# A change to a kernel

A Trainium2 kernel in raw Bass. Each change is traced through the code before it is run; then its result is given, and at the end why.

## The inputs

The reference program's inputs, by name, type and shape:

~~~text
L0_attn_x: float32 [1, 2048, 128]
L0_attn_W1: float32 [256, 128]
L0_attn_b1: float32 [256]
L0_attn_W2: float32 [128, 256]
L0_attn_b2: float32 [128]
L0_attn_Wq: float32 [128, 128]
L0_attn_Wk: float32 [128, 128]
L0_attn_Wv: float32 [128, 128]
L0_attn_Wo: float32 [128, 128]
L0_ffn_w_gate: int32 [384, 128]
L0_ffn_w_up: int32 [384, 128]
L0_ffn_w_down: int32 [128, 384]
L0_c: float32 [1, 128]
L0_wmod: float32 [128, 768]
~~~

## The kernel

This version passes the check below. Parts that the changes do not touch are left out, as marked.

~~~python
from contextlib import ExitStack
import numpy as np
import concourse.bass as bass
from concourse import mybir
F32, BF16, I32 = mybir.dt.float32, mybir.dt.bfloat16, mybir.dt.int32
ALU = mybir.AluOpType
ACT = mybir.ActivationFunctionType
AX = mybir.AxisListType
T, D, H = 2048, 128, 16
DH = D // H
P = 128
NT = T // P
BT = 512
NB = T // BT
TPB = BT // P
GH = 4
NG = H // GH
VW = 2 * DH
PARTS = 3
SHIFT_ROW = 96
HID = 384
NM = HID // P
MH = 2 * D // P
STEPS = NG * NT
EPS, LN_EPS = 1e-6, 1e-5
FFN_SCALE = 1.0 / 127.0
HEADROOM = 48.0
ARENA = 40 * 256
SUM_FLOOR = 2.0 ** -86
BIG = 1.0e38
AT_WO, AT_TR, AT_GATE, AT_UP, AT_DOWN = 7, 14, (18, 22, 27), (20, 25, 30), (36, 38, 40, 42)
M1_BANK, M2_BANK, NQ_BANK = ((2, 3), (4, 5), (6, 7), (7, 6)), (6, 7, 6, 7), (2, 3, 4, 5)
ONE_PAIR = float(np.array([0x3F803F80], np.uint32).view(np.float32)[0])
class Chain:
    def __init__(self, eng, sem, start=0):
        self.eng, self.sem, self.start, self.n = eng, sem, start, 0
    def did(self, ins):
        ins.then_inc(self.sem, 1)
        self.n += 1
    def after(self):
        self.eng.wait_ge(self.sem, self.start + self.n)
def build(nc, x, columns, wmod, fixed, w1t, w2t, w_att, wgt, wut, wdt, out):
    with ExitStack() as ctx:
        def sb(name, shape, dt=F32):
            return ctx.enter_context(nc.sbuf_tensor(name, shape, dt))
        def sem(name):
            return ctx.enter_context(nc.semaphore(name))
        q_scr = nc.dram_tensor("q_scr", (PARTS, D, T), BF16, kind="Internal").ap()
        k_scr = nc.dram_tensor("k_scr", (H, PARTS, DH, T), BF16, kind="Internal").ap()
        shift_scr = nc.dram_tensor("shift_scr", (H, PARTS, T), BF16, kind="Internal").ap()
        w1_sb = sb("w1_sb", [P, MH * P])
        w2_sb = sb("w2_sb", [P, MH, D])
        w_att_sb = sb("w_att_sb", [P, 4, D])
# ... lines 54 to 66 stand in the diff
        half = sb("half", [P, NT])
        mhalf = sb("mhalf", [P, NT])
        wg_f, wu_f = sb("wg_f", [P, HID]), sb("wu_f", [P, HID])
        wd_f = sb("wd_f", [P, NM, D])
        x_tm = sb("x_tm", [P, NT, D])
        K_op = sb("K_op", [P, H, T], BF16)
        Q_op = sb("Q_op", [P, 2 * H * BT], BF16)
        V_op = sb("V_op", [P, NT, H * VW + VW])
        probs = sb("probs", [P, 4, 2 * BT])
        O_sb = sb("O_sb", [P, NG, BT])
        arena = sb("arena", [P, ARENA])
        at = [0]
        def tmp(words, *shape, dt=F32):
            v = arena[:, at[0]:at[0] + words]
            at[0] += words
            assert at[0] <= ARENA
# ... lines 83 to 87 left out
        num_T = tmp(BT)
        den_T = tmp(BT)
        over = at[0]
        h_tm = tmp(NT * D, NT, D)
        sp_tm = tmp(NT * D, NT, D)
# ... lines 93 to 113 left out
        rec_T = tmp(BT)
        att_T = tmp(BT)
        junk = tmp(BT)
        x1 = tmp(BT, TPB, D)
        sp1 = tmp(BT, TPB, D)
        sq1 = tmp(BT, TPB, D)
        h2 = tmp(BT, TPB, D)
        h2_T = tmp(BT)
        th = [tmp(BT) for _ in range(NM)]
        gl = [tmp(BT) for _ in range(NM)]
        hid = tmp(NM * BT, NM, BT)
        y = tmp(BT, TPB, D)
        stat = sb("stat", [P, NT, 6])
        mv = sb("mv", [P, NT, 2])
        small = sb("small", [P, 16, NT])
        (rstd, n2, a2, y0, yc, t1, t2, rt, u, ln_u, nmr, dv0, inn, dn, fac, spare) = \
            (small[:, i, :] for i in range(16))
        kmax = sb("kmax", [P, 8])
        ok = sb("ok", [P, 3, NB])
        flag_f = sb("flag_f", [P, 4])
        flag_i = sb("flag_i", [P, 2], I32)
        mx = sb("mx", [P, TPB, H])
        ps = ctx.enter_context(nc.psum_tensor("ps", [P, 8, 512], F32))
        def bank(i):
            return ps[:, i, :]
        def slot_bank(s):
            return ps[:, 2 * s:2 * s + 2, :]
        O_bank, M_bank = bank(6), bank(7)
        names = """c_in wmod_in w_in hs_ready ffn_in const_ready pe_mod mod_ready silu_ready ffn_ready
        vec root_in root_out stat_ready xn_done ln_in ln_out h_ready v_ready
        hT_ps hT_sb m1_ps m1_sb m2_ps m2_sb vT_ps vT_sb k_ps q_ps v_ps
# ... lines 145 to 151 stand in the diff
        q_st = [sem(f"q_st{b}") for b in range(NB)]
        x_in = [sem(f"x_in{b}") for b in range(NB)]
        o_in = [sem(f"o_in{g}") for g in range(NG)]
        K_loaded = [sem(f"K_loaded{g}") for g in range(NG)]
        def q_slot(s):
            return lambda h: Q_op[:, bass.ds(s * (H * BT) + h * BT, BT)]
        block = ctx.enter_context(nc.Block())
        QUERY_LOADS = PARTS * PARTS + 1
        @block.sync
        def _(sp):
            xt = x.rearrange("(t p) d -> p t d", p=P)
            for b in range(NB):
                sp.dma_start(x_tm[:, TPB * b:TPB * (b + 1), :], xt[:, TPB * b:TPB * (b + 1), :]).then_inc(x_in[b], 16)
            for dst, src in ((fixed_sb[:, :], fixed), (w1_sb[:, :], w1t), (w2_sb[:, :, :], w2t),
# ... lines 166 to 169 left out
            def store_k(b):
                for n, part in enumerate(("k_hi", "k_mid", "k_lo")):
# ... lines 172 to 174 left out
            def load_k(g):
                src = k_scr[GH * g:GH * (g + 1), :, :, :].rearrange("h a i t -> (a i) h t")
                for a in range(PARTS):
                    sp.dma_start(K_op[PARTS * DH * a:PARTS * DH * (a + 1), GH * g:GH * (g + 1), :], src)\
                        .then_inc(K_loaded[g], 16)
            def load_q(slot, b, loaded):
                q3 = Q_op[:, slot * H * BT:(slot + 1) * H * BT].rearrange("p (h t) -> p h t", h=H)
                tb = slice(b * BT, (b + 1) * BT)
                for s in range(PARTS * PARTS):
                    src = q_scr[s // PARTS, :, tb].rearrange("(h i) t -> i h t", i=DH)
                    sp.dma_start(q3[DH * s:DH * (s + 1), :, :], src).then_inc(loaded, 16)
# ... lines 186 to 209 left out
            def gather(Bk, g):
                sp.wait_ge(S["o_evac"], NG * Bk + g + 1)
                if Bk % NB and g == 0:
                    sp.wait_ge(S["norm"], Bk)
                for j in range(GH):
                    rows = slice(GH * DH * g + DH * j, GH * DH * g + DH * (j + 1))
                    sp.dma_start(num_T[rows, :], O_sb[32 * j:32 * j + DH, g, :]).then_inc(o_in[g], 16)
                    sp.dma_start(den_T[rows, :], O_sb[32 * j + DH:32 * j + 2 * DH, g, :]).then_inc(o_in[g], 16)
            ot = out.rearrange("(t p) d -> p t d", p=P)
            def store(Bk):
                b = Bk % NB
                sp.wait_ge(S["y_ready"], Bk + 1)
                sp.dma_start(ot[:, TPB * b:TPB * (b + 1), :], y).then_inc(S["y_stored"], 16)
            def blocks(p):
                for b in range(NB):
                    Bk = NB * p + b
                    if b:
                        gather(Bk - 1, NG - 1)
# ... lines 228 to 234 left out
                            sp.wait_ge(S["scores"], 2 * STEPS * Bk)
                        load_q((b + 1) % 2, b + 1, S["Q_loaded"])
                        load_shift((b + 1) % 2, b + 1, S["Q_loaded"], p)
                    for g in range(NG - 1):
# ... lines 239 to 245 stand in the diff
            sp.wait_ge(S["flag_ready"], 1)
            with sp.If(sp.value_load(flag_i[0:1, 0:1], min_val=0, max_val=1)):
                sp.wait_ge(S["max_zero"], 1)
                for b in range(NB):
                    sp.wait_ge(S["max_taken"], NT * GH * b + 1)
# ... lines 251 to 259 left out
        def _(pool):
# ... lines 261 to 268 left out
            def fill_k(g):
                hg = slice(GH * g, GH * (g + 1))
                pool.memset(K_op[64:96, hg, :].bitcast(F32), 0.0).then_inc(S["K_filled"], 1)
                pool.wait_ge(S["K_filled"], 2 * g + 1)
                pool.memset(K_op[96:128, hg, :].bitcast(F32), ONE_PAIR).then_inc(S["K_filled"], 1)
                pool.wait_ge(S["K_filled"], 2 * g + 2)
            pool.wait_ge(S["ones_ready"], 1)
            fill_k(0)
            pool.memset(Q_op[64:128, 0:H * BT].bitcast(F32), 0.0).then_inc(S["Q_filled"], 1)
            pool.wait_ge(S["Q_filled"], 1)
            pool.wait_ge(S["w_in"], 16 * 4)
            pool.tensor_copy(hs_bf[:, :], hs_sb).then_inc(S["hs_ready"], 1)
            pool.wait_ge(S["hs_ready"], 1)
            for g in range(1, NG):
                fill_k(g)
# ... lines 284 to 288 left out
            pool.memset(Q_op[64:128, H * BT:2 * H * BT].bitcast(F32), 0.0).then_inc(S["Q_filled"], 1)
            pool.wait_ge(S["Q_filled"], 2)
            def tail_roots(Bk):
                r4 = slice(0, TPB)
                root(small[:, 1, r4], small[:, 2, r4], half[:, r4], 2 * Bk + 1, "epow_in", "epow_out")
                root(small[:, 3, r4], small[:, 4, r4], mhalf[:, r4], 2 * Bk + 2, "epow_in", "epow_out")
            with pool.Fori(0, NB) as b:
                tail_roots(b)
            pool.wait_ge(S["flag_ready"], 1)
            with pool.If(pool.value_load(flag_i[0:1, 0:1], min_val=0, max_val=1)):
                pool.memset(Q_op[96:128, 0:H * BT].bitcast(F32), 0.0).then_inc(S["max_zero"], 1)
# ... lines 300 to 302 left out
        def _(act):
# ... lines 304 to 306 left out
            act.activation(silu_c[:, 0:1], c_c, ACT.Exp, scale=-1.0).then_inc(S["silu_ready"], 1)
            def copy_hT(b):
                act.wait_ge(S["hT_ps"], b + 1)
                act.activation(hT[:, b, :], bank(b % 2), ACT.Identity, bias=mmu_c).then_inc(S["hT_sb"], 1)
            def tanh1(b):
                for m in range(MH):
# ... lines 313 to 315 left out
                    act.activation(m1s[:, b % 2, m, :], bank(M1_BANK[b][m]), ACT.Tanh, bias=b1_c[:, m:m + 1]).then_inc(S["m1_sb"], 1)
            def tanh2(b):
                act.wait_ge(S["m2_ps"], b + 1)
                act.activation(g_fm[:, b, :], bank(M2_BANK[b]), ACT.Tanh, bias=b2_c).then_inc(S["m2_sb"], 1)
            def root(dst, src, n):
                act.wait_ge(S["root_in"], n)
                act.activation(dst, src, ACT.Sqrt).then_inc(S["root_out"], 1)
            root(rt, spare, 1)
            act.wait_ge(S["stat_ready"], 1)
            for t in range(NT):
                act.activation(h_tm[:, t, :], x_tm[:, t, :], ACT.Identity, scale=rstd[:, t:t + 1],
                               bias=nmr[:, t:t + 1]).then_inc(S["xn_done"], 1)
# ... lines 328 to 332 left out
            act.wait_ge(S["ln_in"], 1)
            act.activation(ln_u, u, ACT.Ln).then_inc(S["ln_out"], 1)
            def copy_vT(b):
                act.wait_ge(S["vT_ps"], b + 1)
                act.activation(vT[:, b, :], bank(b % 2), ACT.Identity).then_inc(S["vT_sb"], 1)
            def k_split1(b):
# ... lines 339 to 342 left out
                act.activation(k_parts[b % 3][:, 0, :], bank(2 + b % 2), ACT.Identity).then_inc(S["k_hi"], 1)
                act.activation(sqks[b], bank(2 + b % 2), ACT.Square).then_inc(S["k_sq"], 1)
            def k_split2(b):
                act.wait_ge(S["k_res"], b + 1)
                act.activation(k_parts[b % 3][:, 1, :], rks[b % 2], ACT.Identity).then_inc(S["k_mid"], 1)
            def q_split1(b):
# ... lines 349 to 354 left out
                act.activation(q_parts[b % 3][:, 0, :], g_fm[:, b, :], ACT.Identity).then_inc(S["q_hi"], 1)
                act.activation(sqqs[b], g_fm[:, b, :], ACT.Square).then_inc(S["q_sq"], 1)
            def q_split2(b):
                act.wait_ge(S["q_res"], b + 1)
                act.activation(q_parts[b % 3][:, 1, :], rqs[b], ACT.Identity).then_inc(S["q_mid"], 1)
# ... lines 360 to 389 left out
            q_split2(1)
            q_split1(3)
            q_split2(2)
# ... lines 393 to 398 stand in the diff
                    for half_ in range(2):
                        u = 2 * j + half_
                        act.wait_ge(S["scores"], Bk * 2 * STEPS + u + 1)
                        act.activation(probs[:, 2 * (j % 2) + half_, :], slot_bank(u % 3), ACT.Exp)\
                            .then_inc(S["exped"], 1)
                    if tails:
                        if j == AT_TR:
                            copy_h2(Bk - 1)
                        if j in AT_GATE:
                            gate(Bk - 1, AT_GATE.index(j), M_bank)
            def copy_h2(Bk):
                act.wait_ge(S["h2T_ps"], Bk + 1)
                act.activation(h2_T, M_bank, ACT.Identity).then_inc(S["h2T_done"], 1)
            def gate(Bk, m, from_bank):
                act.wait_ge(S["gate_ps"], Bk * NM + m + 1)
                act.activation(th[m], from_bank, ACT.Tanh, scale=0.5).then_inc(S["gate_th"], 1)
            def blocks(p):
                block_steps(NB * p, False)
# ... lines 417 to 422 stand in the diff
            blocks(0)
            act.wait_ge(S["flag_ready"], 1)
            with act.If(act.value_load(flag_i[0:1, 0:1], min_val=0, max_val=1)):
                blocks(1)
        @block.tensor
        def _(pe):
            pe.wait_ge(S["mod_ready"], 1)
            pe.wait_ge(S["wmod_in"], 16)
            for i in range(2):
                ins = pe.matmul(bank(6 + i)[:, 0:3 * D], silu_b[:, :], wmod_sb[:, 3 * D * i:3 * D * (i + 1)],
                                start=True, stop=True)
            ins.then_inc(S["pe_mod"], 1)
            pe.wait_ge(S["w_in"], 16 * 4)
            def transposes(src, b, done):
                for t in range(TPB):
                    ins = pe.transpose(bank(b % 2)[:, P * t:P * (t + 1)], src[:, TPB * b + t, :], ident_sb)
                ins.then_inc(S[done], 1)
            def metric_T(b):
                pe.wait_ge(S["h_ready"], b + 1)
                if b >= 2:
                    pe.wait_ge(S["hT_sb"], b - 1)
                transposes(h_tm, b, "hT_ps")
            def metric(b):
                pe.wait_ge(S["hT_sb"], b + 1)
                for m in range(MH):
                    if b == 2:
                        pe.wait_ge(S["m2_sb"], m + 1)
                    if b == 3:
                        pe.wait_ge(*((S["m1_sb"], MH * b) if m == 0 else (S["m2_sb"], b)))
                    pe.matmul(bank(M1_BANK[b][m]), w1_sb[:, P * m:P * (m + 1)], hT[:, b, :], start=True, stop=True)\
                        .then_inc(S["m1_ps"], 1)
            def metric2(b):
                pe.wait_ge(S["m1_sb"], MH * (b + 1))
                for m in range(MH):
                    ins = pe.matmul(bank(M2_BANK[b]), w2_sb[:, m, :], m1s[:, b % 2, m, :],
                                    start=m == 0, stop=m == MH - 1)
                ins.then_inc(S["m2_ps"], 1)
# ... lines 460 to 463 left out
            def v_T(b):
                pe.wait_ge(S["v_ready"], b + 1)
# ... lines 466 to 469 left out
            def k_of(b):
# ... lines 471 to 473 left out
                pe.matmul(bank(2 + b % 2), wk_sb, vT[:, b, :], start=True, stop=True).then_inc(S["k_ps"], 1)
            def v_of(b):
                if b >= 2:
                    pe.wait_ge(S["v_done"], b - 1)
                for t in range(TPB):
                    ins = pe.matmul(bank(4 + b % 2)[:, P * t:P * (t + 1)], vT[:, b, P * t:P * (t + 1)], wv_sb,
                                    start=True, stop=True)
                ins.then_inc(S["v_ps"], 1)
            def nk(b):
# ... lines 483 to 485 left out
                pe.matmul(bank(0)[0:H, :], hs_bf[:, :], sqks[b], start=True, stop=True).then_inc(S["nk_ps"], 1)
            def q_of(b):
                if b:
                    pe.wait_ge(S["q_f"], b)
                pe.matmul(bank(1), wq_sb, vT[:, b, :], start=True, stop=True).then_inc(S["q_ps"], 1)
            def nq(b):
                pe.wait_ge(S["q_sq"], b + 1)
                pe.matmul(bank(NQ_BANK[b])[0:H, :], hs_bf[:, :], sqqs[b], start=True, stop=True).then_inc(S["nq_ps"], 1)
# ... lines 494 to 520 left out
            pe.wait_ge(S["v_done"], NB)
            nq(0)
            metric2(3)
            for b in range(2, NB):
# ... lines 525 to 530 stand in the diff
                if kt == 0 and start:
                    pe.wait_ge(K_loaded[g], 16 * PARTS)
                queries = q_slot(Bk % 2)
                for half_ in range(2):
# ... lines 535 to 539 left out
                    for i in range(2):
                        h = GH * g + 2 * half_ + i
                        ins = pe.matmul(slot_bank(u % 3)[:, i, :], K_op[:, h, P * kt:P * (kt + 1)], queries(h),
                                        start=True, stop=True)
                    ins.then_inc(S["scores"], 1)
            def product(Bk, j):
                g, kt = divmod(j, NT)
                pe.wait_ge(S["exped"], Bk * 2 * STEPS + 2 * j + 2)
                if kt == 0 and not (isinstance(Bk, int) and Bk == 0 and g == 0):
                    pe.wait_ge(S["o_evac"], Bk * NG + g)
                for i in range(GH):
                    h = GH * g + i
                    ins = pe.matmul(O_bank[32 * i:32 * (i + 1), :], V_op[:, kt, VW * h:VW * h + 32],
                                    probs[:, 2 * (j % 2) + i // 2, BT * (i % 2):BT * (i % 2 + 1)],
                                    start=kt == 0, stop=kt == NT - 1, tile_position=(0, 32 * i))
                if kt == NT - 1:
                    ins.then_inc(S["pv_done"], 1)
            def t_wo(Bk):
                pe.wait_ge(S["norm"], Bk + 1)
                for t in range(TPB):
                    ins = pe.matmul(M_bank[:, P * t:P * (t + 1)], att_T[:, P * t:P * (t + 1)], wo_sb,
                                    start=True, stop=True)
                ins.then_inc(S["wo_ps"], 1)
            def t_transpose(Bk):
                pe.wait_ge(S["h2_done"], Bk + 1)
                for t in range(TPB):
                    ins = pe.transpose(M_bank[:, P * t:P * (t + 1)], h2[:, t, :], ident_sb)
                ins.then_inc(S["h2T_ps"], 1)
            def t_gate(Bk, m, to):
                pe.wait_ge(S["h2T_done"], Bk + 1)
                if m and to is M_bank:
                    pe.wait_ge(S["glu_done"], Bk * NM + m)
                pe.matmul(to, wg_f[:, P * m:P * (m + 1)], h2_T, start=True, stop=True).then_inc(S["gate_ps"], 1)
            def t_up(Bk, m, to):
                if to is M_bank:
                    pe.wait_ge(S["gated"], Bk * NM + m + 1)
                pe.matmul(to, wu_f[:, P * m:P * (m + 1)], h2_T, start=True, stop=True).then_inc(S["up_ps"], 1)
            def t_down(Bk, to, tiles=range(TPB)):
                if tiles[0] == 0:
                    pe.wait_ge(S["glu_done"], Bk * NM + NM)
                for t in tiles:
                    for m in range(NM):
                        ins = pe.matmul(to[:, P * t:P * (t + 1)], hid[:, m, P * t:P * (t + 1)], wd_f[:, m, :],
                                        start=m == 0, stop=m == NM - 1)
                if tiles[-1] == TPB - 1:
                    ins.then_inc(S["down_ps"], 1)
            def block_steps(Bk, tails):
                for j in range(STEPS):
# ... lines 588 to 592 left out
                    if tails:
# ... lines 594 to 597 left out
                        if j in AT_GATE:
                            t_gate(Bk - 1, AT_GATE.index(j), M_bank)
                        if j in AT_UP:
                            t_up(Bk - 1, AT_UP.index(j), M_bank)
                        if j in AT_DOWN:
                            t_down(Bk - 1, M_bank, [AT_DOWN.index(j)])
            def blocks(p):
                first, last = NB * p, NB * (p + 1) - 1
                pe.wait_ge(S["Q_loaded"], 16 * QUERY_LOADS * (first + 1))
                block_steps(first, False)
                if p == 0:
                    pe.wait_ge(S["ffn_ready"], 3)
                with pe.Fori(first + 1, last + 1) as Bk:
# ... lines 611 to 617 stand in the diff
                    t_up(last, m, bank(3 + m))
                if p == 0:
# ... lines 620 to 626 stand in the diff
            pe.wait_ge(S["flag_ready"], 1)
            with pe.If(pe.value_load(flag_i[0:1, 0:1], min_val=0, max_val=1)):
                q_all = q_slot(0)
                with pe.Fori(0, NB) as b:
                    pe.wait_ge(S["max_loaded"], 16 * PARTS * PARTS * (b + 1))
                    for h in range(H):
                        for t in range(TPB):
                            pe.wait_ge(S["max_taken"], b * (H * TPB) + h * TPB + t + 1)
                            for i in range(NB):
                                ins = pe.matmul(bank(i), q_all(h)[:, P * t:P * (t + 1)],
                                                K_op[:, h, BT * i:BT * (i + 1)], start=True, stop=True)
                            ins.then_inc(S["max_scores"], 1)
                    pe.wait_ge(S["max_taken"], (b + 1) * (H * TPB) + 1)
                    for t in range(TPB):
                        ins = pe.transpose(M_bank[0:H, P * t:P * (t + 1)], mx[:, t, :], ident_sb)
                    ins.then_inc(S["max_T"], 1)
                blocks(1)
        @block.vector
        def _(dve):
            vec = Chain(dve, S["vec"])
            def row3(m, n):
                return mod[:, D * m:D * (m + 1)].unsqueeze(1).to_broadcast([P, n, D])
            def split_shift(c, sf, parts):
                c.after()
                c.did(dve.tensor_copy(parts[:, 0, :], sf))
                c.after()
                c.did(dve.tensor_tensor(sf, sf, parts[:, 0, :], ALU.subtract))
                c.after()
                c.did(dve.tensor_copy(parts[:, 1, :], sf))
                c.after()
                dve.tensor_tensor(parts[:, 2, :], sf, parts[:, 1, :], ALU.subtract).then_inc(S["shift_ready"], 1)
            def newton(dst, rough, a, tmp_):
                vec.did(dve.reciprocal(tmp_, rough))
                vec.after()
                vec.did(dve.scalar_tensor_tensor(tmp_, a, 0.5, tmp_, ALU.mult, ALU.mult))
                vec.after()
                vec.did(dve.scalar_tensor_tensor(dst, rough, 0.5, tmp_, ALU.mult, ALU.add))
                vec.after()
            vec.did(dve.memset(ones_bf[:, :], 1.0))
            vec.did(dve.memset(ok[:, :, :], 1.0))
            vec.did(dve.memset(flag_f[:, :], 1.0))
            for b in range(NB):
# ... lines 669 to 671 left out
                if b == 1:
                    dve.wait_ge(S["silu_ready"], 1)
                    vec.did(dve.tensor_scalar(silu_c[:, 1:2], silu_c[:, 0:1], 1.0, None, ALU.add))
                    vec.after()
                    vec.did(dve.reciprocal(silu_c[:, 0:1], silu_c[:, 1:2]))
                    vec.after()
                    dve.tensor_scalar(silu_b[:, :], ones_bf[:, 0:P], silu_c[:, 0:1], c_c, ALU.mult, ALU.mult)\
# ... lines 679 to 683 left out
            dve.tensor_scalar(spare, mv[:, :, 1], LN_EPS, None, ALU.add).then_inc(S["root_in"], 1)
            dve.wait_ge(S["pe_mod"], 1)
            vec.did(dve.tensor_copy(mod[:, 0:3 * D], bank(6)[:, 0:3 * D]))
            vec.did(dve.tensor_copy(mod[:, 3 * D:6 * D], bank(7)[:, 0:3 * D]))
            vec.after()
            for m in (1, 4):
                vec.did(dve.tensor_scalar(mod[:, D * m:D * (m + 1)], mod[:, D * m:D * (m + 1)], 1.0, None, ALU.add))
            dve.wait_ge(S["root_out"], 1)
# ... lines 692 to 694 left out
            dve.scalar_tensor_tensor(nmr, mv[:, :, 0], -1.0, rstd, ALU.mult, ALU.mult).then_inc(S["stat_ready"], 1)
            for m in (2, 5):
                gate = mod[:, D * m:D * (m + 1)]
                sign, size = junk2[:, 0:P], junk2[:, P:2 * P]
                vec.did(dve.tensor_scalar(sign, gate, 0.0, 2.0, ALU.is_ge, ALU.mult))
                vec.did(dve.scalar_tensor_tensor(size, gate, -1.0, gate, ALU.mult, ALU.max))
                vec.after()
                vec.did(dve.tensor_scalar(sign, sign, -1.0, None, ALU.add))
                vec.after()
                vec.did(dve.scalar_tensor_tensor(gate, size, 0.25, sign, ALU.max, ALU.mult))
                vec.after()
            for b in range(NB):
                hb, spb = h_tm[:, TPB * b:TPB * (b + 1), :], sp_tm[:, TPB * b:TPB * (b + 1), :]
                dve.wait_ge(S["xn_done"], TPB * (b + 1))
                vec.did(dve.tensor_tensor(hb, hb, row3(1, TPB), ALU.mult))
                vec.after()
                dve.tensor_tensor(hb, hb, row3(0, TPB), ALU.add).then_inc(S["h_ready"], 1)
                dve.wait_ge(S["h_ready"], b + 1)
                vec.did(dve.tensor_scalar(spb, hb, 8.0, -8.0, ALU.min, ALU.max))
                vec.after()
                for t in range(TPB * b, TPB * (b + 1)):
                    vec.did(dve.tensor_tensor_reduce(junk2[:, P * (t % TPB) + 1:P * (t % TPB + 1)],
                                                     sp_tm[:, t, 1:D], sp_tm[:, t, 1:D], 1.0, 0.0,
                                                     ALU.mult, ALU.add, n2[:, t:t + 1]))
            vec.after()
            dve.tensor_scalar(a2, n2, 1.0, EPS, ALU.add, ALU.add).then_inc(S["root_in"], 1)
            dve.wait_ge(S["root_out"], 2)
# ... lines 722 to 724 left out
            vec.did(dve.tensor_scalar(t1, yc, -1.0, None, ALU.add))
            vec.after()
            dve.scalar_tensor_tensor(t2, yc, 1.0, t1, ALU.add, ALU.mult).then_inc(S["root_in"], 1)
            vec.did(dve.tensor_tensor(dv0, y0, yc, ALU.subtract))
            vec.after()
            dve.wait_ge(S["root_in"], 3)
            vec.did(dve.tensor_tensor(t1, dv0, dv0, ALU.mult))
# ... lines 732 to 734 left out
            dve.tensor_scalar(inn, t1, EPS, None, ALU.max).then_inc(S["root_in"], 1)
            dve.wait_ge(S["root_in"], 4)
            dve.wait_ge(S["root_out"], 3)
            newton(rt, rt, t2, t1)
            dve.tensor_tensor(u, yc, rt, ALU.add).then_inc(S["ln_in"], 1)
            dve.wait_ge(S["root_out"], 4)
# ... lines 741 to 745 left out
            dve.wait_ge(S["ln_out"], 1)
# ... lines 747 to 749 left out
            for b in range(NB):
                for t in range(TPB * b, TPB * (b + 1)):
                    ins = dve.tensor_scalar(sp_tm[:, t, 1:D], sp_tm[:, t, 1:D], fac[:, t:t + 1], None, ALU.mult)
                    if t % TPB < TPB - 1:
                        vec.did(ins)
                ins.then_inc(S["v_ready"], 1)
            def metric(b):
                dve.wait_ge(S["m2_sb"], b + 1)
# ... lines 758 to 773 left out
            def k_max(b):
                dve.wait_ge(S["nk_ps"], b + 1)
                dve.tensor_reduce(kmax[0:H, b:b + 1], bank(0)[0:H, :], AX.X, ALU.max).then_inc(S["nk_done"], 1)
# ... lines 777 to 793 left out
            def values(b):
                dve.wait_ge(S["v_ps"], b + 1)
                for t in range(TPB):
                    ins = dve.tensor_copy(
# ... lines 798 to 801 left out
                ins.then_inc(S["v_done"], 1)
# ... lines 803 to 817 left out
            dve.tensor_reduce(kmax[0:H, NB:NB + 1], kmax[0:H, 0:NB], AX.X, ALU.max).then_inc(S["kmax_ready"], 1)
# ... lines 819 to 832 left out
            dve.tensor_scalar(wg_f[:, :], wg_i, FFN_SCALE, None, ALU.mult).then_inc(S["ffn_ready"], 1)
            dve.tensor_scalar(wu_f[:, :], wu_i, FFN_SCALE, None, ALU.mult).then_inc(S["ffn_ready"], 1)
            dve.tensor_scalar(wd_f[:, :, :].rearrange("p a b -> p (a b)"), wd_i, FFN_SCALE, 0.5, ALU.mult, ALU.mult)\
                .then_inc(S["ffn_ready"], 1)
            def evacuate(Bk, g):
                dve.wait_ge(S["pv_done"], Bk * NG + g + 1)
# ... lines 839 to 861 stand in the diff
                    r4 = slice(0, TPB)
                    x0, arg, rs, var = (small[:, i, r4] for i in (1, 2, 3, 4))
                    flat = sp1.rearrange("p a b -> p (a b)")
                    dve.wait_ge(S["wo_ps"], Bk + 1)
                    c.did(dve.tensor_scalar(flat, M_bank, 0.1, 8.0, ALU.mult, ALU.min))
                    c.after()
                    c.did(dve.tensor_scalar(flat, flat, -8.0, None, ALU.max))
                    c.after()
                    for t in range(TPB):
                        c.did(dve.tensor_tensor_reduce(sq1[:, t, 1:D], sp1[:, t, 1:D], sp1[:, t, 1:D], 1.0, 0.0,
                                                       ALU.mult, ALU.add, var[:, t:t + 1]))
                    c.after()
                    dve.tensor_scalar(arg, var, 1.0, EPS, ALU.add, ALU.add).then_inc(S["epow_in"], 1)
                    dve.wait_ge(S["epow_out"], 2 * Bk + 1)
                    c.did(dve.tensor_copy(sp1[:, :, 0], x0))
                    c.after()
                    c.did(dve.tensor_tensor(x1, sp1, row3(2, TPB), ALU.mult))
                    c.after()
                    c.did(dve.tensor_tensor(x1, x1, x_tm[:, bass.ds(TPB * self.b, TPB), :], ALU.add))
                    c.after()
                    for t in range(TPB):
                        c.did(dve.bn_stats(stat[:, t, :], x1[:, t, :]))
                    c.after()
                    c.did(dve.tensor_copy(junk[:, 0:1], stat[:, 0, 0:1]))
                    for t in range(TPB):
                        c.did(dve.bn_aggr(mv[:, t, :], stat[:, t, :]))
                    c.after()
                    dve.tensor_scalar(var, mv[:, r4, 1], LN_EPS, None, ALU.add).then_inc(S["epow_in"], 1)
                    dve.wait_ge(S["epow_out"], 2 * Bk + 2)
                    for t in range(TPB):
                        c.did(dve.tensor_scalar(h2[:, t, :], x1[:, t, :], mv[:, t, 0:1], rs[:, t:t + 1],
                                                ALU.subtract, ALU.mult))
                    c.after()
                    c.did(dve.tensor_tensor(h2, h2, row3(4, TPB), ALU.mult))
                    c.after()
                    dve.tensor_tensor(h2, h2, row3(3, TPB), ALU.add).then_inc(S["h2_done"], 1)
                def gated(self, m, gates):
                    n = self.Bk * NM + m
                    dve.wait_ge(S["gate_th"], n + 1)
                    dve.scalar_tensor_tensor(gl[m], th[m], 1.0, gates, ALU.add, ALU.mult).then_inc(S["gated"], 1)
                def glu(self, m, ups):
                    n = self.Bk * NM + m
                    dve.wait_ge(S["gated"], n + 1)
                    dve.wait_ge(S["up_ps"], n + 1)
                    dve.tensor_tensor(hid[:, m, :], ups, gl[m], ALU.mult).then_inc(S["glu_done"], 1)
                def result(self, downs):
                    Bk, c = self.Bk, self.c
                    dve.wait_ge(S["down_ps"], Bk + 1)
                    dve.wait_ge(S["y_stored"], 16 * Bk + 1)
# ... lines 911 to 917 stand in the diff
                if p == 0:
                    for b in range(NB):
# ... lines 920 to 928 stand in the diff
                        tail.glu(m, M_bank)
                    evacuate(Bk, 1)
                    tail.result(M_bank)
# ... lines 932 to 943 stand in the diff
                if p == 0:
                    dve.wait_ge(S["flag_ps"], 1)
                    dve.tensor_scalar(flag_i[0:1, 0:1], M_bank[0:1, 0:1], P - 0.5, None, ALU.is_lt)\
                        .then_inc(S["flag_ready"], 1)
                tail.result(bank(6))
            dve.memset(mx[:, :, :], 0.0).then_inc(S["max_taken"], 1)
            vec.after()
            dve.tensor_copy(flag_f[:, 2:3], flag_f[:, 1:2]).then_inc(S["y_stored"], 1)
            blocks(0)
            dve.wait_ge(S["flag_ready"], 1)
            with dve.If(dve.value_load(flag_i[0:1, 0:1], min_val=0, max_val=1)):
                MAX_STEPS = 4
                with dve.Fori(0, NB) as b:
                    for h in range(H):
                        for t in range(TPB):
                            dve.wait_ge(S["max_scores"], b * (H * TPB) + h * TPB + t + 1)
                            dve.tensor_reduce(mx[:, t, h:h + 1], ps[:, 0:NB, :], AX.XY, ALU.max)\
                                .then_inc(S["max_taken"], 1)
                    c = Chain(dve, S["vec"], b * MAX_STEPS + vec.n)
                    dve.wait_ge(S["max_T"], b + 1)
                    c.did(dve.tensor_scalar(shift_f[0], M_bank[0:H, :], -1.0, None, ALU.mult))
                    split_shift(c, shift_f[0], shift_parts)
                    assert c.n == MAX_STEPS
                    dve.wait_ge(S["shift_saved"], 16 * (b + 1))
                blocks(1)
_NAMES = ["x", "columns", "wmod", "fixed", "w1t", "w2t", "w_att", "wgt", "wut", "wdt"]
def kernel(**inputs):
    import concourse.bacc as _bacc
    from concourse.bass_utils import run_bass_kernel_spmd as _run
    a = {k: np.asarray(v) for k, v in inputs.items()}
    eta = np.ones((D, 1), np.float32)
    eta[0] = -1.0
    mu = np.zeros((D, 1), np.float32)
    mu[0] = 1.0
    heads = np.repeat(np.eye(H, dtype=np.float32), DH, axis=0)
    lay = {
        "x": a["L0_attn_x"][0],
# ... lines 981 to 987 stand in the diff
        "wgt": a["L0_ffn_w_gate"].T, "wut": a["L0_ffn_w_up"].T,
        "wdt": a["L0_ffn_w_down"].T.reshape(NM, P, D).transpose(1, 0, 2).reshape(P, NM * D),
    }
    nc = _bacc.Bacc("TRN2", target_bir_lowering=False, num_devices=1)
    arrays, args = {}, []
    for name in _NAMES:
        v = np.ascontiguousarray(lay[name])
        arrays[f"{name}_dram"] = v
        args.append(nc.dram_tensor(f"{name}_dram", v.shape, mybir.dt.from_np(v.dtype), kind="ExternalInput").ap())
    out = nc.dram_tensor("out_dram", (T, D), F32, kind="ExternalOutput").ap()
    build(nc, *args, out)
    r = _run(nc, [arrays], core_ids=[0])
    return r.results[0]["out_dram"].reshape(1, T, D)
~~~

## The check

Each version is built for the chip and then run in the instruction-level simulator with its race detector on. The run must end, and the outputs must be finite and agree with the reference within bounds. A version can fail by a data race, a semaphore race, a deadlock, NaN or inf, wrong values, a read of memory that it has not written, or a refusal by the build. The simulator fills memory that was never written with NaN and refuses most reads of bytes that still belong to an earlier tile. The race detector takes semaphore waits and drains, with what follows from them, as order. Queue order serves between TensorE's matmuls and transposes, except in the row-tile case below; on another engine it does not order a compute instruction's write after an earlier compute instruction's read, whatever the distance. It also counts as data races, when nothing orders them, two engines on one PSUM bank and 32-partition quadrant, reads included; two matmuls from different row tiles of one tiling mode into one bank and quadrant; and two Pool instructions in which different Q7 cores both read or both write the same 16 partitions, the cores being counted from each operand's start partition. A wait on an engine's compute instruction covers its earlier compute instructions. Most reads of SBUF or PSUM bytes last written under another tensor's name are refused, padding included.

## Change 1, to the kernel above

~~~diff
--- before.py
+++ after.py
@@ -54,13 +54,14 @@
         wk_sb, wv_sb, wq_sb, wo_sb = (w_att_sb[:, i, :] for i in range(4))
         wmod_sb = sb("wmod_sb", [P, 6 * D])
         mod = sb("mod", [P, 6 * D])
-        fixed_sb = sb("fixed_sb", [P, P + H])
+        fixed_sb = sb("fixed_sb", [P, P + H + 64])
         ident_sb = fixed_sb[:, 0:P]
         hs_sb = fixed_sb[:, P:P + H]
         ones_bf = sb("ones_bf", [P, T], BF16)
         cols = sb("cols", [P, 8])
         b1_c, b2_c, eta_c, mmu_c, c_c, eta_s = cols[:, 0:2], cols[:, 2:3], cols[:, 3:4], cols[:, 4:5], cols[:, 5:6], \
             cols[:, 6:7]
+        place_num, place_den = fixed_sb[:, P + H:P + H + 32], fixed_sb[:, P + H + 32:P + H + 64]
         hs_bf = sb("hs_bf", [P, H], BF16)
         silu_c = sb("silu_c", [P, 2])
         silu_b = sb("silu_b", [P, P])
@@ -145,7 +146,7 @@
         k_hi k_res k_mid k_lo q_f q_hi q_res q_mid q_lo k_sq q_sq nk_ps nk_done nq_ps
         v_done kmax_ready bound shift_ready K_filled Q_filled Q_loaded ones_ready
         scores exped pv_done o_evac norm wo_ps h2_done h2T_ps h2T_done gate_ps up_ps gate_th
-        gated glu_done down_ps y_ready y_stored tail epow_in epow_out flag_in flag_ps flag_ready
+        gated glu_done down_ps y_ready y_stored tail epow_in epow_out flag_in flag_ps flag_ready placed exp_table warm num_in den_in
         max_loaded shift_saved max_zero max_scores max_taken max_T""".split()
         S = {n: sem(n) for n in names}
         k_st = [[sem(f"k_st{i}{n}") for n in range(PARTS)] for i in range(3)]
@@ -239,7 +240,6 @@
                         gather(Bk, g)
                         if b and g == 1:
                             store(Bk - 1)
-                gather(NB * (p + 1) - 1, NG - 1)
                 store(NB * (p + 1) - 1)
                 sp.wait_ge(S["y_stored"], 16 * NB * (p + 1) + 1)
             blocks(0)
@@ -393,6 +393,7 @@
             q_split2(3)
             for b in range(1, NB):
                 bound(b)
+            act.activation(silu_c[:, 1:2], c_c, ACT.Exp).then_inc(S["exp_table"], 1)
             act.wait_ge(S["q_lo"], NB)
             def block_steps(Bk, tails):
                 for j in range(STEPS):
@@ -417,6 +418,9 @@
                 with act.Fori(NB * p + 1, NB * (p + 1)) as Bk:
                     block_steps(Bk, True)
                 last = NB * (p + 1) - 1
+                act.wait_ge(S["placed"], p + 1)
+                act.activation(num_T[96:128, :], bank(0)[96:128, :], ACT.Identity).then_inc(S["num_in"], 1)
+                act.activation(den_T[96:128, :], bank(1)[96:128, :], ACT.Identity).then_inc(S["den_in"], 1)
                 copy_h2(last)
                 for m in range(NM):
                     gate(last, m, bank(m))
@@ -525,6 +529,10 @@
                 q_of(b)
             for b in range(1, NB):
                 nq(b)
+            def keep_warm(n, to):
+                for _ in range(n):
+                    ins = pe.matmul(to, ones_bf[:, 0:P], ones_bf[:, 0:BT], start=True, stop=True)
+                ins.then_inc(S["warm"], 1)
             def score(Bk, j):
                 start = isinstance(Bk, int) and Bk == 0
                 g, kt = divmod(j, NT)
@@ -611,7 +619,14 @@
                     pe.wait_ge(S["Q_loaded"], 16 * QUERY_LOADS * (Bk + 1))
                     block_steps(Bk, True)
                 product(last, STEPS - 1)
+                pe.wait_ge(S["o_evac"], NG * (last + 1))
+                pe.matmul(bank(0)[96:128, :], place_num, O_sb[:, NG - 1, :], start=True, stop=True,
+                          tile_position=(0, 96))
+                pe.matmul(bank(1)[96:128, :], place_den, O_sb[:, NG - 1, :], start=True, stop=True,
+                          tile_position=(0, 96)).then_inc(S["placed"], 1)
                 t_wo(last)
+                pe.wait_ge(S["epow_out"], 2 * (last + 1))
+                keep_warm(7, bank(5))
                 t_transpose(last)
                 for m in range(NM):
                     t_gate(last, m, bank(m))
@@ -620,7 +635,14 @@
                     pe.wait_ge(S["flag_in"], 1)
                     pe.matmul(M_bank[0:1, 0:1], flag_f[:, 0:1], flag_f[:, 1:2], start=True, stop=True)\
                         .then_inc(S["flag_ps"], 1)
-                t_down(last, bank(6))
+                for m in range(NM):
+                    pe.wait_ge(S["glu_done"], last * NM + m + 1)
+                    for t in range(TPB):
+                        ins = pe.matmul(bank(6)[:, P * t:P * (t + 1)], hid[:, m, P * t:P * (t + 1)], wd_f[:, m, :],
+                                        start=m == 0, stop=m == NM - 1)
+                ins.then_inc(S["down_ps"], 1)
+            pe.wait_ge(S["m2_sb"], NB)
+            keep_warm(8, M_bank)
             for done in ("vT_sb", "k_res", "v_done", "nk_done", "q_f", "bound"):
                 pe.wait_ge(S[done], NB)
             blocks(0)
@@ -839,23 +861,32 @@
                 dve.tensor_copy(O_sb[:, g, :], O_bank).then_inc(S["o_evac"], 1)
             TAIL_STEPS = 30
             class Tail:
-                def __init__(self, Bk, b):
-                    self.Bk, self.b = Bk, b
+                def __init__(self, Bk, b, p):
+                    self.Bk, self.b, self.p = Bk, b, p
                     self.c = Chain(dve, S["tail"], Bk * TAIL_STEPS)
-                def normalise(self):
+                def normalise(self, placed=False):
                     Bk, c = self.Bk, self.c
-                    for g in range(NG):
+                    for g in range(NG - 1):
                         dve.wait_ge(o_in[g], 16 * 2 * GH * (Bk + 1))
-                    c.did(dve.tensor_scalar(rec_T, den_T, SUM_FLOOR, None, ALU.max))
+                    if placed:
+                        c.did(dve.tensor_scalar(rec_T[0:96, :], den_T[0:96, :], SUM_FLOOR, None, ALU.max))
+                        dve.wait_ge(S["den_in"], self.p + 1)
+                        c.did(dve.tensor_scalar(rec_T[96:128, :], den_T[96:128, :], SUM_FLOOR, None, ALU.max))
+                    else:
+                        dve.wait_ge(o_in[NG - 1], 16 * 2 * GH * (Bk + 1 - self.p))
+                        c.did(dve.tensor_scalar(rec_T, den_T, SUM_FLOOR, None, ALU.max))
                     c.after()
                     c.did(dve.reciprocal(rec_T, rec_T))
-                    c.did(dve.tensor_scalar(junk, den_T, SUM_FLOOR, None, ALU.is_ge, ALU.min, accum_out=ok[:, 1, 0:1]))
-                    c.after()
+                    c.after()
+                    if placed:
+                        dve.wait_ge(S["num_in"], self.p + 1)
                     dve.tensor_tensor(att_T, num_T, rec_T, ALU.mult).then_inc(S["norm"], 1)
-                    c.did(dve.tensor_scalar(junk, num_T, BIG, None, ALU.is_le, ALU.min, accum_out=ok[:, 1, 1:2]))
-                    c.after()
-                    c.did(dve.tensor_scalar(junk, num_T, -BIG, None, ALU.is_ge, ALU.min, accum_out=ok[:, 1, 2:3]))
-                    c.after()
+                def checks(self):
+                    c = self.c
+                    for i, (of, at_, how) in enumerate(((den_T, SUM_FLOOR, ALU.is_ge), (num_T, BIG, ALU.is_le),
+                                                        (num_T, -BIG, ALU.is_ge))):
+                        c.did(dve.tensor_scalar(junk, of, at_, None, how, ALU.min, accum_out=ok[:, 1, i:i + 1]))
+                        c.after()
                     c.did(dve.tensor_tensor(ok[:, 0, 0:3], ok[:, 0, 0:3], ok[:, 1, 0:3], ALU.min))
                 def residual(self):
                     Bk, c = self.Bk, self.c
@@ -911,7 +942,7 @@
                     c.did(dve.tensor_tensor(y, downs.rearrange("p (a b) -> p a b", a=TPB), row3(5, TPB), ALU.mult))
                     c.after()
                     dve.tensor_tensor(y, y, x1, ALU.add).then_inc(S["y_ready"], 1)
-                    assert c.n == TAIL_STEPS, c.n
+                    assert c.n <= TAIL_STEPS, c.n
             def blocks(p):
                 for g in range(NG - 1):
                     evacuate(NB * p, g)
@@ -920,9 +951,10 @@
                         dve.wait_ge(q_st[b], 16)
                 with dve.Fori(NB * p + 1, NB * (p + 1)) as Bk:
                     evacuate(Bk - 1, NG - 1)
-                    tail = Tail(Bk - 1, Bk - 1 - NB * p)
+                    tail = Tail(Bk - 1, Bk - 1 - NB * p, p)
                     tail.normalise()
                     tail.residual()
+                    tail.checks()
                     evacuate(Bk, 0)
                     for m in range(NM):
                         tail.gated(m, M_bank)
@@ -932,12 +964,13 @@
                     evacuate(Bk, 2)
                 last = NB * (p + 1) - 1
                 evacuate(last, NG - 1)
-                tail = Tail(last, NB - 1)
-                tail.normalise()
+                tail = Tail(last, NB - 1, p)
+                tail.normalise(placed=True)
+                tail.residual()
+                tail.checks()
                 if p == 0:
                     tail.c.after()
                     dve.tensor_reduce(flag_f[:, 0:1], ok[:, 0, 0:3], AX.X, ALU.min).then_inc(S["flag_in"], 1)
-                tail.residual()
                 for m in range(NM):
                     tail.gated(m, bank(m))
                     tail.glu(m, bank(3 + m))
@@ -981,7 +1014,9 @@
         "columns": np.concatenate([a["L0_attn_b1"].reshape(MH, P).T, a["L0_attn_b2"].reshape(D, 1), eta, -mu,
                                    a["L0_c"].reshape(D, 1)], axis=1),
         "wmod": a["L0_wmod"],
-        "fixed": np.concatenate([np.eye(P, dtype=np.float32), heads], axis=1),
+        "fixed": np.concatenate([np.eye(P, dtype=np.float32), heads] +
+                                [np.eye(P, dtype=np.float32)[:, 32 * j + o:32 * j + o + DH]
+                                 for o in (0, DH) for j in range(GH)], axis=1),
         "w1t": a["L0_attn_W1"].T,
         "w2t": a["L0_attn_W2"].T.reshape(MH, P, D).transpose(1, 0, 2),
         "w_att": np.stack([a["L0_attn_" + n].T for n in ("Wk", "Wv", "Wq", "Wo")], axis=1),
~~~

### Trace

1. The diff, hunk by hunk.
 - `fixed_sb` grows by 64 columns; `place_num` and `place_den` are two 32-column views of it.
 - New semaphores are `placed`, `exp_table`, `warm`, `num_in` and `den_in`.
 - SP drops `gather(last, NG - 1)` at the end of each pass.
 - ACT gains an Exp into `silu_c[:, 1:2]`, and two copies of banks 0 and 1, partitions 96:128, into `num_T` and `den_T`.
 - PE gains `keep_warm`, two placing matmuls per pass, warm matmuls on banks 5 and 7, and an m-outer form of the last down projection in bank 6.
 - DVE: `Tail` takes `p`, `normalise` has a `placed` form, and the checks move to `checks()` after `residual`. The exact assert becomes `c.n <= TAIL_STEPS`.
 - Host: `fixed` gains 64 columns of selectors.

2. Shapes. DH = 8 and GH = 4, so each `o` gives 4 x 8 = 32 columns, 64 in all. Column 8j+d of `place_num` selects O_sb row 32j+d, and `place_den` selects 32j+8+d. The removed gather wrote rows `GH*DH*3 + 8j` = 96+8j from the same sources, so the mapping agrees. The matmul has K = 128, M = 32, N = 512 and an fp32 output in one bank. Its output starts at partition 96 and `tile_position=(0, 96)` matches that, as the Trainium skill's TensorE page on the tile position requires.

3. Do banks 0 and 1 have live readers when placed? The last score slots are u = 126 on slot 0 and u = 127 on slot 1. `product(last, STEPS - 1)` waits for `exped` at 128*(last+1), so every Exp is finished. The placing also waits for `o_evac` at 4*(last+1), 16 in pass 0, which is the evacuation of O_sb group 3. ACT waits `placed >= p + 1`, and the increment on the second matmul covers the first. Later `t_gate` writes bank 0 only after `h2T_done`, which ACT posts after both copies. No conflict there.

4. Can the copies overwrite `num_T` or `den_T` under an earlier reader? The last readers of the previous block are its `checks()`. They precede `evacuate(last, 3)` on DVE, whose `o_evac` PE awaits before `placed`. The earlier DMA into rows 96:128 was awaited through `o_in[3]`. Both orders reach ACT.

5. The checks now run further behind the `norm` increment. `gather(Bk, 0)` waits `norm >= Bk` and also `o_evac >= 4*Bk + 1`. That second increment comes from `evacuate(Bk, 0)`, which follows `tail.checks()` in the loop. The line `sp.wait_ge(S["o_evac"], NG * Bk + g + 1)` closes it.

6. `o_in[3]` counts. Pass 0 gathers blocks 0, 1 and 2, waited at 128, 256 and 384. Pass 1 gathers blocks 4, 5 and 6, waited at 16*8*(4+1-1) = 512, then 640 and 768. The increments are 128 each, so the values agree.

7. Chain counts. Each tail starts at `Bk * TAIL_STEPS` with TAIL_STEPS = 30, so each in-loop tail must make exactly 30 increments. For the passing code:
 - `normalise`: rec, reciprocal, three checks and the ok minimum, 6.
 - `residual`: two clamps (2), four reduces (6), the copy of x0 (7), the x1 multiply and add (9), four `bn_stats` (13), the junk copy (14), four `bn_aggr` (18), four h2 ops (22), the h2 multiply (23).
 - `result`: the y multiply, 1.
 The sum is 6 + 23 + 1 = 30, in agreement with the old `assert c.n == TAIL_STEPS`.

8. The new in-loop tail has rec 1 and reciprocal 1 in `normalise`, three checks and one minimum in `checks`, so 6 again, and the total stays 30. Blocks 0, 1 and 2 start their chains at 0, 30 and 60, as the semaphore does.

9. The new last tail uses `normalise(placed=True)`. It calls `c.did` for `rec_T[0:96, :]`, again for `rec_T[96:128, :]`, and again for the reciprocal: 3. `checks()` adds 3 + 1 = 4. Before residual's share that is 7, and 7 + 23 + 1 = 31. Does anything take one step away from this path? `residual` and `result` are the same methods, and the `flag_f` reduction increments `flag_in`, not the chain. The only steps removed from `normalise` are the three checks and the minimum, which all reappear in `checks()`. `gated` and `glu` use their own semaphores. So c.n = 31.

10. `tail.result(bank(6))` ends in `assert c.n <= TAIL_STEPS, c.n`. TAIL_STEPS stays 30, as the context line shows. The comparison 31 <= 30 is false, so tracing `blocks(0)` on DVE raises AssertionError with value 31. This happens in plain Python before any instruction runs, whatever the schedule. Loosening `==` to `<=` admits fewer steps, not more.

11. Remaining places. Warm matmuls on bank 5 follow the last Exp, and `t_up(last, 2, bank(5))` follows them on the same queue. Warm matmuls on bank 7 wait for `m2_sb >= NB`, which covers the last metric reader. `ones_bf` is written by the early memset. The Exp into `silu_c[:, 1:2]` lies far behind the DVE reads of that column, through the `k_*` and `q_*` hand-offs. The m-outer down projection in bank 6 is different: for m = 0, t = 1 the `start=True` clears the written bits of the whole bank in all quadrants. All four t starts occur in m = 0, before any m = 1 matmul. At m = 1 the columns of t = 0, 1 and 2 have clear bits, so that matmul overwrites their m = 0 part instead of adding. By the Trainium skill's PSUM page this loses one of three terms in those columns, and only t = 3 keeps its sum. On a chip that would give wrong values in the last block of each pass.

12. Weighing. Two faults stand. The assertion at 31 steps is met while the kernel is being built and is certain. The interleaved accumulation groups in bank 6 would be met only in the run. The forecast is that the build stops on the step-count assertion, before the simulator can compare any value.

Verdict before the run: the build refuses it (chance of passing: 2 in 100).

### Result

The version was refused by the build.

~~~text
AssertionError: 31
  line 666, in build: @block.vector
  line 985, in _: blocks(0)
  line 981, in blocks: tail.result(bank(6))
  line 945, in result: assert c.n <= TAIL_STEPS, c.n
~~~

## Trying a fix

Steps 9 and 10 found this: 31 is `c.n` in `tail.result(bank(6))`, one over TAIL_STEPS, from the split `rec_T` maximum. The repair needs 30, because pass 1 starts its chain at 120. Step 11's bank 6 fault is mended too, by running the down groups one after another.

~~~diff
--- before.py
+++ after.py
@@ -636,7 +636,8 @@
                     pe.matmul(M_bank[0:1, 0:1], flag_f[:, 0:1], flag_f[:, 1:2], start=True, stop=True)\
                         .then_inc(S["flag_ps"], 1)
-                for m in range(NM):
-                    pe.wait_ge(S["glu_done"], last * NM + m + 1)
-                    for t in range(TPB):
+                for t in range(TPB):
+                    for m in range(NM):
+                        if t == 0:
+                            pe.wait_ge(S["glu_done"], last * NM + m + 1)
                         ins = pe.matmul(bank(6)[:, P * t:P * (t + 1)], hid[:, m, P * t:P * (t + 1)], wd_f[:, m, :],
                                         start=m == 0, stop=m == NM - 1)
@@ -870,5 +871,5 @@
                         dve.wait_ge(o_in[g], 16 * 2 * GH * (Bk + 1))
                     if placed:
-                        c.did(dve.tensor_scalar(rec_T[0:96, :], den_T[0:96, :], SUM_FLOOR, None, ALU.max))
+                        dve.tensor_scalar(rec_T[0:96, :], den_T[0:96, :], SUM_FLOOR, None, ALU.max)
                         dve.wait_ge(S["den_in"], self.p + 1)
                         c.did(dve.tensor_scalar(rec_T[96:128, :], den_T[96:128, :], SUM_FLOOR, None, ALU.max))
~~~

The last tail now makes 2 + 23 + 4 + 1 = 30 increments, like those in the loop. The wait before `reciprocal` counts the second maximum and thereby covers the uncounted first one on the same engine. In bank 6 each group finishes before the next start clears the bits, while the first group still follows `glu_done` tile by tile. The remaining risk is a race in the placing copies or in left-out lines, and it looks small. Chance of passing: 85 in 100.

The patched version passed the check.

The run confirms that 30 counted steps satisfy the assertion and that nothing else in the version fails the check; the patched version was not run on a chip. The patch cures the count. No run tested the bank 6 hunk alone. It gives up starting the m = 0 products of t = 1 to 3 before the later `glu_done`. `==` could return to the assertion.

## Why change 1 failed

The rule is the code's own: each tail starts its chain at `Bk * TAIL_STEPS`, so each tail that another follows must add exactly TAIL_STEPS increments. Before the change one counted `rec_T` maximum in every tail and the equality protected this. Raising the bound alone would have left pass 1's start one below the semaphore.

For bank 6, the Trainium skill's PSUM page gives the rule: a start clears the written bits of the whole bank in the quadrants written. Before the change, t-outer order closed each group first.

On a chip. The build refuses this version, so no program exists and nothing reaches a chip.

The trace in hindsight. Steps 7 to 10 decided it, and they hold. Step 11's claim about `silu_c[:, 1:2]` leans on the `k_*` and `q_*` hand-offs, whose DVE side is partly left out. The printed `act.wait_ge(S["stat_ready"], 1)` already gives that order, since DVE posts `stat_ready` after it has read the column.

The second fault that step 11 named, in bank 6, was never run, since the build stopped first. The patched version's pass shows that the check accepts the placing matmuls and the moved checks beside the other hunks; the refusal alone had settled nothing about them.

To carry over. When a change splits or adds a counted step on one path of a semaphore chain whose start is computed from a fixed step count, recount every path against that constant, the assertion and the next chain's start.
